# A change to a kernel

A Trainium2 kernel in raw Bass. Each change is traced through the code before it is run; then its result is given, and at the end why.

## The inputs

From the reference program:

~~~python
kernel_name = 'mk_adaln_ffn_d1_seqx_r8_3a8685'
~~~

The reference program's inputs, by name, type and shape:

~~~text
x: float32 [32, 32, 512]
itok_B_0_23: int32 [32]
L0_cond_W: float32 [512, 512]
L0_cond_b: float32 [512]
L0_cond_lora_As: float32 [32, 512, 16]
L0_cond_lora_Bs: float32 [32, 16, 512]
L0_ffn_router_w: float32 [512, 16]
L0_ffn_router_b: float32 [16]
L0_ffn_router_bias: float32 [16]
L0_ffn_ew1: float32 [16, 512, 128]
L0_ffn_eb1: float32 [16, 128]
L0_ffn_ew2: float32 [16, 512, 128]
L0_ffn_eb2: float32 [16, 128]
L0_ffn_ew3: float32 [16, 128, 512]
L0_ffn_eb3: float32 [16, 512]
L0_ffn_sw1: float32 [512, 256]
L0_ffn_sb1: float32 [256]
L0_ffn_sw2: float32 [512, 256]
L0_ffn_sb2: float32 [256]
L0_ffn_sw3: float32 [256, 512]
L0_ffn_sb3: float32 [512]
~~~

## The kernel

This version passes the check below. Parts that the changes do not touch are left out, as marked.

~~~python
from contextlib import ExitStack
import concourse.bass as bass
from concourse import mybir
F32 = mybir.dt.float32
F32R = mybir.dt.float32r
I32 = mybir.dt.int32
U32 = mybir.dt.uint32
BF16 = mybir.dt.bfloat16
ALU = mybir.AluOpType
ACT = mybir.ActivationFunctionType
AX = mybir.AxisListType
P = 128
SEQS, SEQ_LEN, DIM = 32, 32, 512
T = SEQS * SEQ_LEN
TILES = T // P
KC = DIM // P
SLOTS, RANK = 32, 16
LORA_SCALE = 32 / RANK
SEQ_PER_GROUP = P // RANK
COLS, QUARTER = 32, P // 32
GROUPS_L = SEQS * RANK // P
GT = T // GROUPS_L
E, INTER, SHARED = 16, 128, 256
GROUPS, PER_GROUP, LIM, K = 4, 4, 2, 2
PAIRS = 4
TOP = 8
BLOCKS = (K * T + E * (P - 1)) // P
FULL = K * T // P
BPAD = 32
W12 = KC * 2 * INTER
IC = SHARED // P
HALF = T // 2
XCHUNKS = GROUPS_L + 1
WARM_UP = 16
LOW_ON_PE = (5, 6, 7)
STACK = 96
BIG = 3.0e38
UNROLL = 4
AHEAD = UNROLL + 2
XT_RING = 4
EXPERTS_PER_LOAD = 4
ARENA_KIB = 180
LOOP_END = BLOCKS - BLOCKS % UNROLL
DRAINED = BLOCKS - LOOP_END
Y_RING = UNROLL
LOOP_AT, LEFT_AT, LOW_AT = range(BPAD, BPAD + 3)
STORED_AT, LOW_STORED_AT = BPAD + 4, BPAD + 4 + Y_RING
LOW_BLOCKS = (K * T - T) // P
UPPER_W12 = E // 2 * W12
assert E // 2 == TILES == 2 * GROUPS_L
assert K <= LIM and 2 * PAIRS == TILES and P == 1 << 7
assert LOOP_END == 28 and DRAINED == UNROLL - 1 == 3 and FULL % UNROLL == 0
def program(nc, x, xT, seq_slot, condWT, cond_b, lora, router_w, router_b, router_bias,
            w12, b12, w3, b3s, sw12, sb12, sw3, out):
    xt_rows = nc.dram_tensor("xt_rows", (T, DIM), F32, kind="Internal").ap()
    y_rows = nc.dram_tensor("y_rows", (K * T + BLOCKS * P, DIM), F32, kind="Internal").ap()
    with ExitStack() as ctx:
        def sb(name, shape, dt=F32):
            return ctx.enter_context(nc.sbuf_tensor(name, shape, dt))
        def sem(name):
            return ctx.enter_context(nc.semaphore(name))
        bank = [ctx.enter_context(nc.psum_tensor(f"bank{i}", [P, 512], F32)) for i in range(8)]
        rw_raw = sb("rw_raw", [P, KC, E])
        rw_split = sb("rw_split", [P, KC, 2, E], F32R)
        b3s_raw = sb("b3s_raw", [STACK, DIM])
        b3s_split = sb("b3s_split", [STACK, DIM], F32R)
        condb_sb = sb("condb_sb", [P, DIM])
        rbias_sb = sb("rbias_sb", [P, E])
        sb12_sb = sb("sb12_sb", [P, 2, IC])
        lh_at = -(-nc.sbuf_base // 32) * 32
        sb("lh_area", [P, 3 * GT])
        lhT_sb = nc.alloc_sbuf_tensor_at("lhT_sb", [P, GT], F32, offset=lh_at)
        lhT_split = (nc.alloc_sbuf_tensor_at("lhT_h", [P, GT], F32R, offset=lh_at + 4 * GT),
                     nc.alloc_sbuf_tensor_at("lhT_l", [P, GT], F32R, offset=lh_at + 8 * GT))
        gate = nc.alloc_sbuf_tensor_at("gate", [P, TILES, STACK], F32, offset=lh_at)
        arena_at = nc.sbuf_base
        sb("arena", [P, ARENA_KIB * 256])
        def at(kib, name, shape, dt=F32):
            return nc.alloc_sbuf_tensor_at(name, shape, dt, offset=arena_at + kib * 1024)
        xT_split = [(at(32 + 8 * g, f"xT_h{g}", [P, 2, KC, P], F32R), at(36 + 8 * g, f"xT_l{g}", [P, 2, KC, P], F32R))
                    for g in range(GROUPS_L)]
        w12_sb = at(0, "w12_sb", [P, E * W12])
        low_sb = at(0, "low_sb", [P, UPPER_W12 + TILES * DIM])
        high_sb = at(16, "high_sb", [P, TILES, DIM])
        diag = at(48, "diag", [P, len(LOW_ON_PE), P])
        condW_split = at(64, "condW_h", [P, KC, DIM], F32R), at(72, "condW_l", [P, KC, DIM], F32R)
        xT_raw = at(80, "xT_raw01", [P, 2, 2, KC, P])
        xT_raw2 = at(164, "xT_raw2", [P, 2, KC, P])
        condW_raw = at(88, "condW_raw", [P, KC, DIM])
        sw12_raw = at(88, "sw12_raw", [P, 2, KC, SHARED])
        w3_sb = at(64, "w3_sb", [P, E * DIM])
        xtT_split = [(at(96, "xtT_h0", [P, KC, HALF], F32R), at(104, "xtT_l0", [P, KC, HALF], F32R)),
                     (at(112, "xtT_h1", [P, KC, HALF], F32R), at(120, "xtT_l1", [P, KC, HALF], F32R))]
        b12_sb = at(96, "b12_sb", [P, E * 2 * INTER])
        x_sb = at(112, "x_sb", [P, TILES, DIM])
        sw12_split = at(128, "sw12_h", [P, 2, KC, SHARED], F32R), at(136, "sw12_l", [P, 2, KC, SHARED], F32R)
        xgT_sb = at(128, "xgT_sb", [P, 2, KC, P])
        y_ring = at(132, "y_ring01", [P, 2, DIM]), at(176, "y_ring23", [P, 2, DIM])
        pre_sb = at(136, "pre_sb", [P, 2, 2 * INTER])
        gl_sb = at(138, "gl_sb", [P, 2, INTER])
        h_sb = at(139, "h_sb", [P, 2, INTER])
        hT_sb = at(140, "hT_sb", [P, 2, P])
        sw3_raw = at(144, "sw3_raw", [P, IC, DIM])
# ... lines 104 to 115 left out
        sg_sb = at(176, "sg_sb", [P, 2, HALF])
        ident = sb("ident", [P, P])
        ones = sb("ones", [P, P])
        upper_b = sb("upper_b", [P, P], BF16)
# ... lines 120 to 141 left out
        pick = sb("pick", [P, TILES, K], U32)
        val = sb("val", [P, K, TILES])
        tmp = sb("tmp", [P, TILES, E])
        red = sb("red", [P, TILES])
        red2 = sb("red2", [P, TILES])
        sel = sb("sel", [P, K, TILES, E])
        chosen = sb("chosen", [P, TILES, E], BF16)
        gateT = sb("gateT", [STACK, T], F32R)
        padded_i = sb("padded_i", [P, E], I32)
        padded = sb("padded", [P, E], I32)
# ... lines 152 to 178 left out
        slot_no = sb("slot_no", [P, BPAD])
        seq_in, small_in, x_in, b12_in, sw3_in = (
            sem("seq_in"), sem("small_in"), sem("x_in"), sem("b12_in"), sem("sw3_in"))
        condW_in = [sem(f"condW_in{k}") for k in range(KC)]
        xT_in = [sem(f"xT_in{c}") for c in range(XCHUNKS)]
# ... lines 184 to 196 left out
        logits_done, shifted, exp_done, dve_step = sem("logits_done"), sem("shifted"), sem("exp_done"), sem("dve_step")
        chosen_ready, counts_done, ranks_done, onehots_ready, slots_done = (
            sem("chosen_ready"), sem("counts_done"), sem("ranks_done"), sem("onehots_ready"), sem("slots_done"))
        hs_hi, hs_done, sw3_hi, sw3_done = sem("hs_hi"), sem("hs_done"), sem("sw3_hi"), sem("sw3_done")
        b3s_in, b3s_hi, b3s_done, gate_ones = sem("b3s_in"), sem("b3s_hi"), sem("b3s_done"), sem("gate_ones")
        ahead_read, low_known, low_stored = sem("ahead_read"), sem("low_known"), sem("low_stored")
        left_ready, blk_hit_ready, blk_tok_ready, slot_row_ready = (
            sem("left_ready"), sem("blk_hit_ready"), sem("blk_tok_ready"), sem("slot_row_ready"))
        slot_tok_ready, eid_ready, gate_ready, gateT_done, gateT_copied = (
            sem("slot_tok_ready"), sem("eid_ready"), sem("gate_ready"), sem("gateT_done"), sem("gateT_copied"))
        sh_gate_done, sh_up_done, sh_silu, sh_hidden = (
            sem("sh_gate_done"), sem("sh_up_done"), sem("sh_silu"), sem("sh_hidden"))
        gathered = [sem(f"gathered{s}") for s in range(4)]
        xg_turned, xgT_copied, a_done, pre_ready, act_ready, h_ready = (
            sem("xg_turned"), sem("xgT_copied"), sem("a_done"), sem("pre_ready"), sem("act_ready"), sem("h_ready"))
        h_turned, hT_copied, y_done, y_copied = sem("h_turned"), sem("hT_copied"), sem("y_done"), sem("y_copied")
        y_scattered = [sem(f"y_scattered{s}") for s in range(Y_RING)]
        shared_done, acc_shared = sem("shared_done"), sem("acc_shared")
        diag_ready = sem("diag_ready")
        low_in = sem("low_in")
        high_in = [sem(f"high_in{n}") for n in range(TILES // 2)]
        acc_done, out_stored = sem("acc_done"), sem("out_stored")
        def xT_place(g):
            return xT_raw2 if g == 2 else xT_raw[:, g % 3]
        def xt_place(i):
            return xt_ring[i % XT_RING // 2][:, i % 2, :]
        def y_place(s):
            return y_ring[s % Y_RING // 2][:, s % 2, :]
        def stored(eng, at, least):
            return [eng.value_load(eid[0:1, at + s:at + s + 1], min_val=16 * least // Y_RING,
                                   max_val=16 * -(-BLOCKS // Y_RING)) for s in range(Y_RING)]
        def cond_bank(i):
            return bank[(0, 1, 7)[i % 3]]
        def hidden_bank(u, m):
            return bank[((7, 0), (2, 3), (1, 5), (7, 6))[u][m]]
        def shared_bank(i):
            return bank[(7, 0, 1, 2, 3, 4, 5, 6)[i]]
        def low_tiles(first, i, n=1):
            return low_sb[:, bass.ds(first + i * DIM, n * DIM)]
        def low_at(eng):
            return eng.value_load(eid[0:1, LOW_AT:LOW_AT + 1], min_val=0, max_val=UPPER_W12)
        def last_group(eng):
            return eng.value_load(eid[0:1, LOOP_AT:LOOP_AT + 1], min_val=FULL - UNROLL, max_val=LOOP_END - UNROLL)
        def blocks_left(eng):
            return eng.value_load(eid[0:1, LEFT_AT:LEFT_AT + 1], min_val=0, max_val=DRAINED)
        def each_group(eng, first, top, group):
            with eng.Fori(first, FULL, UNROLL) as b:
                group(b)
            with eng.If(top >= FULL):
                with eng.Fori(FULL, LOOP_END, UNROLL) as b:
                    with eng.If(b < top + UNROLL):
                        group(b)
        def drained(eng, left, drain):
            for n in range(1, DRAINED + 1):
                with eng.If(left == n):
                    drain(n)
        def load_experts(eng, first, last, w_sb, w):
            n, width = min(EXPERTS_PER_LOAD, last - first), w.shape[-1]
            for e in range(first, last, n):
                eng.dma_start(w_sb[:, e * width:(e + n) * width].rearrange("p (e c) -> p e c", e=n),
                              w[e:e + n].rearrange("e p c -> p e c")).then_inc(experts_in, 16)
        def xT_chunk(c):
            return (0, slice(c, c + 1)) if c < 2 else (c - 1, slice(0, 2))
        block = ctx.enter_context(nc.Block())
        @block.sync
        def _(sp):
            sp.dma_start(slot_i[:], seq_slot).then_inc(seq_in, 16)
            def load_xT(c):
                g, tiles = xT_chunk(c)
                if c == 4:
                    sp.wait_ge(xT_done, 2)
                    sp.wait_ge(lh_done, 1)
                sp.dma_start(xT_place(g)[:, tiles],
                             xT.rearrange("(g i) p k t -> g p i k t", i=2)[g][:, tiles]).then_inc(xT_in[c], 16)
# ... lines 271 to 297 left out
            for i in range(TILES):
                sp.wait_ge(y_copied, UNROLL + i)
                sp.dma_start(x_sb[:, i, :], x[i * P:(i + 1) * P, :]).then_inc(x_in, 16)
            by_tile = y_rows[0:K * T, :].rearrange("(k i p) d -> k p i d", k=K, p=P)
            sp.wait_ge(low_known, 1)
            first = low_at(sp)
            low_counts = stored(sp, LOW_STORED_AT, LOW_BLOCKS)
            counts = stored(sp, STORED_AT, FULL)
# ... lines 306 to 309 left out
            for n in range(TILES // 2):
                sp.dma_start(low_tiles(first, 2 * n, 2).rearrange("p (i d) -> p i d", i=2), by_tile[0][:, 2 * n:2 * n + 2]
                             ).then_inc(low_in, 16)
            for s in range(Y_RING):
                sp.wait_ge(y_scattered[s], counts[s])
# ... lines 315 to 318 left out
            for n in range(TILES):
                sp.wait_ge(acc_done, n + 1)
                sp.dma_start(out[n * P:(n + 1) * P, :], x_sb[:, n, :]).then_inc(out_stored, 16)
            sp.wait_ge(out_stored, 16 * TILES)
        @block.gpsimd
        def _(pool):
            pool.iota(part_i[:], pattern=[[0, 1]], base=0, channel_multiplier=1).then_inc(consts_ready, 1)
            pool.iota(cols_i[:], pattern=[[1, P]], base=0, channel_multiplier=0).then_inc(consts_ready, 1)
            pool.iota(slot_no_i[:], pattern=[[P, BPAD]], base=0, channel_multiplier=1).then_inc(consts_ready, 1)
            pool.memset(ident[:], 0.0).then_inc(pool_step, 1)
            pool.memset(lmask[:], LORA_SCALE).then_inc(pool_step, 1)
            pool.memset(ones[:], 1.0).then_inc(pool_step, 1)
            pool.memset(tri16[:], 1.0).then_inc(pool_step, 1)
            pool.memset(both[:], 0.0).then_inc(pool_step, 1)
            pool.wait_ge(pool_step, 5)
            pool.affine_select(out=ident[:], in_=ident[:], compare_op=ALU.not_equal, fill=1.0, base=0,
                               pattern=[[-1, P]], channel_multiplier=1).then_inc(consts_ready, 1)
            pool.affine_select(out=lmask[:], in_=lmask[:], compare_op=ALU.is_ge, fill=0.0, base=0,
# ... lines 337 to 342 left out
            pool.wait_ge(pool_step, 7)
            pool.tensor_tensor(lmask[:, 0:QUARTER], lmask[:, 0:QUARTER], lmask[:, QUARTER:], ALU.add).then_inc(consts_ready, 1)
            def gather_lora(g):
                if g >= 2:
                    pool.wait_ge(loraA_turned, g - 1)
                    pool.wait_ge(loraB_done, g - 1)
                pool.indirect_dma_start(lora_raw[:, g % 2, :], None, lora,
                                        bass.IndirectOffsetOnAxis(ap=lora_row[:, g:g + 1], axis=0)).then_inc(lora_in[g], 16)
# ... lines 351 to 376 left out
            def gather(b):
                if b >= 4:
                    pool.wait_ge(xg_turned, b - 3)
                pool.indirect_dma_start(xg_sb[:, b % 4, :], None, xt_rows,
                                        bass.IndirectOffsetOnAxis(ap=slot_tok[:, b:b + 1], axis=0)
                                        ).then_inc(gathered[b % 4], 16)
            def scatter(b):
                pool.wait_ge(y_copied, b + 1)
                pool.indirect_dma_start(y_rows, bass.IndirectOffsetOnAxis(ap=slot_row[:, b:b + 1], axis=0),
                                        y_place(b), None).then_inc(y_scattered[b % Y_RING], 16)
            def group(g):
                for b in range(g * UNROLL, (g + 1) * UNROLL):
                    if b + AHEAD < BPAD:
                        gather(b + AHEAD)
                    scatter(b)
            for b in range(AHEAD):
                gather(b)
            pool.wait_ge(slot_row_ready, 1)
            pool.wait_ge(eid_ready, 1)
            top = last_group(pool)
            for g in range(LOOP_END // UNROLL):
                if g * UNROLL < FULL:
                    group(g)
                else:
                    with pool.If(top >= g * UNROLL):
                        group(g)
            left = blocks_left(pool)
            for g in range(FULL // UNROLL, LOOP_END // UNROLL + 1):
                with pool.If(top == (g - 1) * UNROLL):
                    for n in range(DRAINED):
                        with pool.If(left > n):
                            scatter(g * UNROLL + n)
        @block.scalar
        def _(act):
            def hi_xT(c):
                g, tiles = xT_chunk(c)
                act.wait_ge(xT_in[c], 16)
                act.copy(xT_split[g][0][:, tiles], xT_place(g)[:, tiles]).then_inc(xT_hi, 1)
            def hi_condW(k):
                act.wait_ge(condW_in[k], 16)
                act.copy(condW_split[0][:, k, :], condW_raw[:, k, :]).then_inc(condW_hi, 1)
            def hi_lora(g):
                act.wait_ge(loraA_turned, g + 1)
                if g >= 2:
                    act.wait_ge(lh_done, g - 1)
                act.copy(loraA_sb[:, g % 2], bank[5][:].rearrange("p (k r) -> p k r", k=KC)).then_inc(loraA_copied, 1)
                if g >= 2:
                    act.wait_ge(cond_done, 2 * g - 2)
                act.copy(loraB_split[0][:, g % 2], lora_raw[:, g % 2, DIM:2 * DIM]).then_inc(loraB_hi, 1)
            def hi_lhT(g):
                act.wait_ge(lh_masked, g + 1)
                if g >= 1:
                    act.wait_ge(cond_done, 2 * g)
                act.copy(lhT_split[0][:, 0:P], lhT_sb[:, 0:P]).then_inc(lhT_hi, 1)
            def hi_xtT(i):
                act.wait_ge(xt_turned, i + 1)
                n, t = i * P // HALF, i * P % HALF
                act.copy(xtT_split[n][0][:, :, t:t + P],
                         bank[2 + i % 2][:].rearrange("p (k t) -> p k t", k=KC)).then_inc(xtT_hi, 1)
            def exps(q):
                tiles = slice(2 * q, 2 * q + 2)
                act.wait_ge(shifted, q + 1)
                act.activation(ex[:, tiles], lgs[:, tiles], ACT.Exp).then_inc(exp_done, 1)
            def copy_lgT(q):
                act.wait_ge(lgT_done, q + 1)
                act.activation(lgT[:], bank[6][0:2 * E, 0:2 * P], ACT.Identity, bias=rb_col[:, 0:1]).then_inc(lgT_copied, 1)
# ... lines 443 to 475 left out
            def gate_silu(u):
                act.wait_ge(sh_gate_done, u + 1)
                if u >= 2:
                    act.wait_ge(sh_hidden, u - 1)
                act.activation(sg_sb[:, u % 2, :], hidden_bank(u, 0)[:], ACT.Silu,
                               bias=sb12_sb[:, 0, u % IC:u % IC + 1]).then_inc(sh_silu, 1)
            def hi_hs(u):
                act.wait_ge(sh_hidden, u + 1)
                n, c = u // IC, u % IC
                act.copy(hsT_split[0][:, c, n * HALF:(n + 1) * HALF], hsT_sb[:, c, n * HALF:(n + 1) * HALF]).then_inc(hs_hi, 1)
# ... lines 486 to 495 left out
            act.wait_ge(b3s_in, 16)
            act.copy(b3s_split[:], b3s_raw[:]).then_inc(b3s_hi, 1)
            gate_silu(3)
            def copy_xgT(b, s):
                act.wait_ge(xg_turned, b + 1)
                act.copy(xgT_sb[:, s % 2], bank[s % 2][:].rearrange("p (k t) -> p k t", k=KC)).then_inc(xgT_copied, 1)
            def silu(b, s):
                act.wait_ge(pre_ready, b + 1)
                act.activation(gl_sb[:, s % 2, :], pre_sb[:, s % 2, 0:INTER], ACT.Silu).then_inc(act_ready, 1)
            def copy_hT(b, s):
                act.wait_ge(h_turned, b + 1)
                act.copy(hT_sb[:, s % 2, :], bank[4][:, 0:P]).then_inc(hT_copied, 1)
            def steps(b, s):
                copy_hT(b, s)
                copy_xgT(b + 2, s + 2)
                silu(b + 1, s + 1)
            act.wait_ge(sh_up_done, 2 * IC)
            copy_xgT(0, 0)
            copy_xgT(1, 1)
            for n in range(2):
                act.wait_ge(gateT_done, n + 1)
                act.copy(gateT[:, n * 512:(n + 1) * 512], bank[4 + n][0:STACK, :]).then_inc(gateT_copied, 1)
            silu(0, 0)
            hi_hs(3)
            act.wait_ge(eid_ready, 1)
            top = last_group(act)
            left = blocks_left(act)
            def group(b):
                for s in range(UNROLL):
                    steps(b + s, s)
            def drain(n):
                for s in range(n):
                    copy_hT(top + (UNROLL + s), s)
                    if s + 2 < n:
                        copy_xgT(top + (UNROLL + s + 2), s + 2)
                    if s + 1 < n:
                        silu(top + (UNROLL + s + 1), s + 1)
            each_group(act, 0, top, group)
            drained(act, left, drain)
            for n, i in enumerate(LOW_ON_PE):
                act.activation(diag[:, n, :], ident[:], ACT.Copy, scale=val[:, 0, i:i + 1]).then_inc(diag_ready, 1)
        @block.vector
        def _(dve):
            made = [0]
            def then(ins):
                made[0] += 1
                ins.then_inc(dve_step, 1)
                dve.wait_ge(dve_step, made[0])
            def over_tiles(ap, n=TILES):
                return ap.unsqueeze(1).to_broadcast([P, n, E])
            def over_experts(ap, n=TILES):
                return ap.unsqueeze(2).to_broadcast([P, n, E])
            dve.wait_ge(consts_ready, 3)
            then(dve.tensor_scalar(part16_i[:], part_i[:], RANK - 1, None, ALU.bitwise_and))
            then(dve.tensor_copy(part16[:], part16_i[:]))
            dve.wait_ge(seq_in, 16)
            then(dve.tensor_copy(slot_f[:], slot_i[:]))
            then(dve.tensor_scalar(slot_f2[:], slot_f[:], float(RANK), None, ALU.mult))
            dve.tensor_scalar(lora_row[:], slot_f2[:], part16[:, 0:1], None, ALU.add).then_inc(lora_row_ready, 1)
            then(dve.tensor_copy(cols[:], cols_i[:, 0:BPAD]))
            then(dve.tensor_copy(slot_no[:], slot_no_i[:]))
            then(dve.tensor_scalar(pair_row[:], slot_no[:, 0:K * TILES], float(-K * T), None, ALU.add))
            def rest(lo, whole, hi, made_sem):
                dve.tensor_tensor(lo, whole, hi.bitcast(F32), ALU.subtract).then_inc(made_sem, 1)
            def lo_condW(k):
                dve.wait_ge(condW_hi, k + 1)
                rest(condW_split[1][:, k, :], condW_raw[:, k, :], condW_split[0][:, k, :], condW_done)
            def lo_xT(c):
                g, tiles = xT_chunk(c)
                hi, lo = xT_split[g]
                dve.wait_ge(xT_hi, c + 1)
                rest(lo[:, tiles], xT_place(g)[:, tiles], hi[:, tiles], xT_done)
            def lo_lora(g):
                dve.wait_ge(loraB_hi, g + 1)
                rest(loraB_split[1][:, g % 2], lora_raw[:, g % 2, DIM:2 * DIM], loraB_split[0][:, g % 2], loraB_done)
            def mask_lh(g):
                dve.wait_ge(lh_done, g + 1)
                halves = "p (h t) -> p h t"
                dve.tensor_tensor(lhT_sb[:, 0:P].rearrange(halves, h=2),
                                  bank[4][:, 0:P // 2].unsqueeze(1).to_broadcast([P, 2, P // 2]),
                                  lmask[:, 0:QUARTER].rearrange("p q r -> p (q r)").rearrange(halves, h=2), ALU.mult
                                  ).then_inc(lh_masked, 1)
                dve.wait_ge(lhT_hi, g + 1)
                rest(lhT_split[1][:, 0:P], lhT_sb[:, 0:P], lhT_split[0][:, 0:P], lhT_done)
            def lo_xtT(i):
                dve.wait_ge(xtT_hi, i + 1)
                n, t = i * P // HALF, i * P % HALF
                rest(xtT_split[n][1][:, :, t:t + P], bank[2 + i % 2][:].rearrange("p (k t) -> p k t", k=KC),
                     xtT_split[n][0][:, :, t:t + P], xtT_done)
            lg = bank[6][:, 2 * P:3 * P].rearrange("p (i e) -> p i e", e=E)
            def shift_logits(q):
                tiles = slice(2 * q, 2 * q + 2)
                dve.wait_ge(logits_done, q + 1)
                then(dve.tensor_reduce(red[:, tiles], lg[:, tiles], AX.X, ALU.max))
                dve.tensor_tensor(lgs[:, tiles], lg[:, tiles], over_experts(red[:, tiles], 2), ALU.subtract).then_inc(shifted, 1)
            def choose(q):
                tiles = slice(2 * q, 2 * q + 2)
                dve.wait_ge(exp_done, q + 1)
                then(dve.tensor_reduce(red[:, tiles], ex[:, tiles], AX.X, ALU.add))
                then(dve.reciprocal(red2[:, tiles], red[:, tiles]))
                then(dve.tensor_tensor(tmp[:, tiles], ex[:, tiles], over_experts(red2[:, tiles], 2), ALU.mult))
                then(dve.tensor_tensor(sc[:, tiles], tmp[:, tiles], over_tiles(rbias_sb[:], 2), ALU.add))
                for i in range(2 * q, 2 * q + 2):
                    made[0] += 1
# ... lines 600 to 604 left out
                dve.wait_ge(dve_step, made[0])
                for k, order in enumerate((ALU.min, ALU.max)):
                    then(dve.tensor_tensor(pick[:, tiles, k], best_at[:, tiles, 0], best_at[:, tiles, 1], order))
                by_pick = [P, K, 2, E]
                then(dve.tensor_tensor(sel[:, :, tiles], pick[:, tiles].rearrange("p i k -> p k i").unsqueeze(3).to_broadcast(by_pick),
                                       cols_i[:, 0:E].unsqueeze(1).unsqueeze(1).to_broadcast(by_pick), ALU.is_equal))
                dve.tensor_tensor(chosen[:, tiles], sel[:, 0, tiles], sel[:, 1, tiles], ALU.add).then_inc(chosen_ready, 1)
            lo_condW(0)
            lo_xT(0)
# ... lines 614 to 624 left out
            for i in range(TILES):
                dve.wait_ge(cond_done, i + 1)
                if i >= XT_RING:
                    dve.wait_ge(xt_stored[i % XT_RING], 16 * (i // XT_RING))
                dve.tensor_tensor(xt_place(i), cond_bank(i)[:], condb_sb[:], ALU.add).then_inc(xt_ready, 1)
                if i in (3, 5, 7):
                    shift_logits((i - 3) // 2)
# ... lines 632 to 644 left out
            def hidden(u):
                dve.wait_ge(sh_up_done, u + 1)
                dve.wait_ge(sh_silu, u + 1)
                n, c = u // IC, u % IC
                dve.scalar_tensor_tensor(out=hsT_sb[:, c, n * HALF:(n + 1) * HALF], in0=hidden_bank(u, 1)[:],
                                         scalar=sb12_sb[:, 1, c:c + 1], in1=sg_sb[:, u % 2, :],
                                         op0=ALU.add, op1=ALU.mult).then_inc(sh_hidden, 1)
            dve.wait_ge(consts_ready, 8)
            choose(PAIRS - 2)
# ... lines 654 to 669 left out
            NJ = K * TILES
# ... lines 671 to 678 left out
            then(dve.tensor_reduce(val[:], sel_sc, AX.X, ALU.add))
            then(dve.tensor_tensor(sc[:], sel_sc[:, 0], sel_sc[:, 1], ALU.add))
            hidden(1)
            dve.wait_ge(slots_done, 1)
# ... lines 683 to 688 left out
            hidden(2)
            then(dve.tensor_tensor(ends[:], base[:], padded[:], ALU.add))
            then(dve.tensor_tensor(ecmp, ends[0:1, :].unsqueeze(1).to_broadcast([1, BPAD, E]),
                                   slot_no[0:1, 0:BPAD].unsqueeze(2).to_broadcast([1, BPAD, E]), ALU.is_le))
            then(dve.tensor_reduce(eid_f[:], ecmp, AX.X, ALU.add))
            then(dve.tensor_scalar(nused[:], ends[0:1, E - 1:E], 1.0 / P, None, ALU.mult))
            dve.tensor_scalar(eid[0:1, LEFT_AT:LEFT_AT + 1], nused[:], DRAINED, None, ALU.bitwise_and).then_inc(left_ready, 1)
# ... lines 696 to 700 left out
            dve.engine_nop().then_inc(eid_ready, 1)
            then(dve.tensor_scalar(slot_f32, slot_pair[:], float(K * T), None, ALU.add))
            then(dve.tensor_scalar(slot_empty, slot_pair[:], 0.0, None, ALU.is_equal))
            then(dve.tensor_tensor(slot_empty, slot_empty, slot_no[:], ALU.mult))
            then(dve.tensor_tensor(slot_row[:], slot_f32, slot_empty, ALU.add))
            dve.engine_nop().then_inc(slot_row_ready, 1)
            then(dve.tensor_scalar(slots_back[:], cols[0:1, 0:Y_RING], -1.0, float(Y_RING - 1), ALU.mult, ALU.add))
            then(dve.tensor_scalar(nused_f[:], ends[0:1, E - 1:E], 1.0 / P, None, ALU.mult))
            then(dve.tensor_scalar(low_base[:], padded[0:1, :], 0, None, ALU.is_gt))
# ... lines 710 to 713 left out
            then(dve.tensor_scalar(low_f[:], low_slots[:], 1.0 / P, None, ALU.mult))
            then(dve.tensor_scalar(stored_i[:, 0], slots_back[:], nused_f[:, 0:1], None, ALU.add))
            then(dve.tensor_scalar(stored_i[:, 1], slots_back[:], low_f[:, 0:1], None, ALU.add))
            dve.tensor_scalar(eid[0:1, STORED_AT:STORED_AT + 2 * Y_RING], stored_i[:].rearrange("p a s -> p (a s)"),
                              2, 4, ALU.arith_shift_right, ALU.logical_shift_left).then_inc(low_known, 1)
            hidden(3)
            dve.wait_ge(b12_in, 16)
            def add_bias(b, s):
                e = dve.value_load(eid[0:1, bass.ds(b, 1)], min_val=0, max_val=E - 1)
                dve.wait_ge(a_done, b + 1)
                dve.tensor_tensor(pre_sb[:, s % 2, :], bank[2 + s % 2][:, 0:2 * INTER],
                                  b12_sb[:, bass.ds(e * (2 * INTER), 2 * INTER)], ALU.add).then_inc(pre_ready, 1)
            def times_up(b, s):
                dve.wait_ge(act_ready, b + 1)
                dve.tensor_tensor(h_sb[:, s % 2, :], gl_sb[:, s % 2, :], pre_sb[:, s % 2, INTER:], ALU.mult).then_inc(h_ready, 1)
            def copy_y(b, s):
                dve.wait_ge(y_done, b + 1)
                if not (isinstance(b, int) and b < Y_RING):
                    dve.wait_ge(y_scattered[s % Y_RING], (b - s % Y_RING) * (16 // Y_RING))
                dve.tensor_copy(y_place(s), bank[5 + s % 2][:]).then_inc(y_copied, 1)
            add_bias(0, 0)
            times_up(0, 0)
            def rest_hs(u):
                dve.wait_ge(hs_hi, u + 1)
                n, c = u // IC, u % IC
                unit = (slice(None), c, slice(n * HALF, (n + 1) * HALF))
                rest(hsT_split[1][unit], hsT_sb[unit], hsT_split[0][unit], hs_done)
            def rest_sw3(c):
                dve.wait_ge(sw3_hi, 1)
                rest(sw3_split[1][:, c, :], sw3_raw[:, c, :], sw3_split[0][:, c, :], sw3_done)
            def rest_b3s():
                dve.wait_ge(b3s_hi, 1)
                dve.tensor_tensor(b3s_split[32:64, :], b3s_raw[32:64, :], b3s_split[32:64, :].bitcast(F32), ALU.subtract
                                  ).then_inc(b3s_done, 1)
            for b in range(2 * UNROLL):
# ... lines 749 to 761 left out
                    left = blocks_left(dve)
                if b == 6:
                    first = low_at(dve)
            def group(b):
                for s in range(UNROLL):
                    add_bias(b + (s + 1), s + 1)
                    times_up(b + (s + 1), s + 1)
                    copy_y(b + s, s)
            def drain(n):
                for s in range(n):
                    if s + 1 < n:
                        add_bias(top + (UNROLL + s + 1), s + 1)
                        times_up(top + (UNROLL + s + 1), s + 1)
                    copy_y(top + (UNROLL + s), s)
            each_group(dve, 2 * UNROLL, top, group)
            drained(dve, left, drain)
            dve.wait_ge(x_in, 16 * TILES)
            def add_shared(i, last=False):
                dve.wait_ge(shared_done, i + 1)
                ins = dve.tensor_tensor(x_sb[:, i, :], x_sb[:, i, :], shared_bank(i)[:], ALU.add)
                if last:
                    ins.then_inc(acc_done, 1)
                else:
                    ins.then_inc(acc_shared, 1)
                    dve.wait_ge(acc_shared, i + 1)
            def add_low(i):
                then(dve.scalar_tensor_tensor(out=x_sb[:, i, :], in0=low_tiles(first, i), scalar=val[:, 0, i:i + 1],
                                              in1=x_sb[:, i, :], op0=ALU.mult, op1=ALU.add))
            def add_high(i, last=True):
                dve.wait_ge(high_in[i // 2], 16)
                ins = dve.scalar_tensor_tensor(out=x_sb[:, i, :], in0=high_sb[:, i, :], scalar=val[:, 1, i:i + 1],
                                               in1=x_sb[:, i, :], op0=ALU.mult, op1=ALU.add)
                if last:
                    ins.then_inc(acc_done, 1)
                else:
                    then(ins)
            dve.wait_ge(low_in, 16 * TILES // 2)
            add_low(0)
            add_shared(0)
            add_low(1)
            add_low(2)
            add_shared(1)
            add_low(3)
            add_shared(2)
            add_low(4)
            add_shared(3)
            add_high(0)
            add_high(1)
            add_shared(4)
            add_high(2)
            add_high(3)
            add_shared(5)
            add_high(4)
            add_high(5)
            add_high(6, last=False)
            add_shared(6, last=True)
            add_high(7, last=False)
            add_shared(7, last=True)
        @block.tensor
        def _(pe):
            def product(out, a, b, start, stop):
                for n, (p, q) in enumerate(((0, 0), (0, 1), (1, 0))):
                    mm = pe.matmul(out, a[p], b[q], start=(start and n == 0), stop=(stop and n == 2))
                return mm
            def xT_tile(k, i):
                return [part[:, i % 2, k, :] for part in xT_split[i // 2]]
            def cond_w(i, first, last):
                if first == 0:
                    pe.wait_ge(xT_done, i + 1 if i < 2 else i // 2 + 2)
                    if i >= 3:
                        pe.wait_ge(xt_ready, i - 2)
                for k in range(first, last):
                    if i == 0:
                        pe.wait_ge(condW_done, k + 1)
                    product(cond_bank(i)[:], xT_tile(k, i), [part[:, k, :] for part in condW_split],
                            start=(k == 0), stop=False)
            def turn_lora(g):
                pe.wait_ge(lora_in[g], 16)
                for k in range(KC):
                    mm = pe.transpose(bank[5][:, k * P:(k + 1) * P], lora_raw[:, g % 2, k * P:(k + 1) * P], ident[:])
                mm.then_inc(loraA_turned, 1)
            def lora_h(g):
                pe.wait_ge(loraA_copied, g + 1)
                if g == 0:
                    pe.wait_ge(xT_in[0], 16)
                pe.wait_ge(xT_in[g + 1], 16)
                for k in range(KC):
                    for c in range(QUARTER):
                        cols, t = slice(c * COLS, (c + 1) * COLS), c % 2 * P // 2
                        mm = pe.matmul(bank[4][cols, 0:P // 2], loraA_sb[:, g % 2, k, cols],
                                       xT_place(g)[:, c // 2, k, t:t + P // 2], start=(k == 0), stop=(k == KC - 1))
                mm.then_inc(lh_done, 1)
            def cond_lora(g):
                pe.wait_ge(lhT_done, g + 1)
                pe.wait_ge(loraB_done, g + 1)
                for n, (p, q) in enumerate(((0, 0), (0, 1), (1, 0))):
                    for i in range(2 * g, 2 * g + 2):
                        rows = slice(i % 2 * P // 2, (i % 2 + 1) * P // 2)
                        mm = pe.matmul(cond_bank(i)[:], lhT_split[p][rows, 0:P], loraB_split[q][rows, g % 2, :],
                                       start=False, stop=(n == 2))
                        if n == 2:
                            mm.then_inc(cond_done, 1)
            def turn_xt(i):
                pe.wait_ge(xt_ready, i + 1)
                if i >= 2:
                    pe.wait_ge(xtT_done, i - 1)
                for k in range(KC):
                    mm = pe.transpose(bank[2 + i % 2][:, k * P:(k + 1) * P], xt_place(i)[:, k * P:(k + 1) * P], ident[:])
                mm.then_inc(xt_turned, 1)
            def logits_turned(q):
                pe.wait_ge(xtT_done, 2 * q + 2)
                if q >= 1:
                    pe.wait_ge(shifted, q)
                n, t = 2 * q * P // HALF, 2 * q * P % HALF
                for k in range(KC):
                    for part in range(2):
                        mm = pe.matmul(bank[6][0:2 * E, 0:2 * P], rw_split[:, k].rearrange("p m e -> p (m e)"),
                                       xtT_split[n][part][:, k, t:t + 2 * P],
                                       start=(k == 0 and part == 0), stop=(k == KC - 1 and part == 1))
                mm.then_inc(lgT_done, 1)
            def logits(q):
                if q == 0:
                    pe.wait_ge(pool_step, 9)
                pe.wait_ge(lgT_copied, q + 1)
                for i in range(2 * q, 2 * q + 2):
                    mm = pe.matmul(bank[6][:, 2 * P + i * E:2 * P + (i + 1) * E], lgT[:, (i % 2) * P:(i % 2 + 1) * P],
                                   both[0:2 * E, :], start=True, stop=True)
                mm.then_inc(logits_done, 1)
            def shared_up(u, parts=(0, 1), first=0, last=KC):
                n, c = u // IC, u % IC
                if u == 3 and first == 0 and parts[0] == 0:
                    pe.wait_ge(sh_hidden, 1)
                for m in parts:
                    if u == 3 and m == 1:
                        pe.wait_ge(slot_tok_ready, 1)
                    for k in range(first, last):
                        mm = product(hidden_bank(u, m)[:], [part[:, m, k, c * P:(c + 1) * P] for part in sw12_split],
                                     [part[:, k, :] for part in xtT_split[n]], start=(k == 0), stop=(k == KC - 1))
                    if last == KC:
                        mm.then_inc((sh_gate_done, sh_up_done)[m], 1)
            pe.wait_ge(consts_ready, 4)
            for _ in range(WARM_UP):
                pe.transpose(bank[7][:, 0:P], ident[:], ident[:])
            cond_w(0, 0, KC)
            cond_w(1, 0, KC)
# ... lines 907 to 945 left out
            mm.then_inc(counts_done, 1)
            pe.matmul(bank[4][:, 0:P], upper_b[:], chosen[:].rearrange("p i e -> p (i e)"), start=True, stop=False)
            for i in range(TILES - 1):
                n = TILES - 1 - i
                mm = pe.matmul(bank[4][:, (i + 1) * E:P], ones_b[:], chosen[:, i, :].unsqueeze(1).to_broadcast([P, n, E]),
                               start=False, stop=(i == TILES - 2))
            mm.then_inc(ranks_done, 1)
            shared_up(1, (1,))
# ... lines 954 to 965 left out
            def turn_xg(b, s):
                pe.wait_ge(gathered[s % 4], ((b - s % 4) + 4) * 4)
                for k in range(KC):
                    mm = pe.transpose(bank[s % 2][:, k * P:(k + 1) * P], xg_sb[:, s % 4, k * P:(k + 1) * P], ident[:])
                mm.then_inc(xg_turned, 1)
            def expert_of(b):
                return pe.value_load(eid[0:1, bass.ds(b, 1)], min_val=0, max_val=E - 1)
            def up(b, s, e, first, last):
                if first == 0:
                    pe.wait_ge(xgT_copied, b + 1)
                for k in range(first, last):
                    mm = pe.matmul(bank[2 + s % 2][:, 0:2 * INTER], xgT_sb[:, s % 2, k, :],
                                   w12_sb[:, bass.ds(e * W12 + k * 2 * INTER, 2 * INTER)],
                                   start=(k == 0), stop=(k == KC - 1))
                if last == KC:
                    mm.then_inc(a_done, 1)
            def turn_h(b, s):
                if isinstance(b, int) and b == 0:
                    pe.wait_ge(gateT_copied, 2)
                    pe.wait_ge(sh_hidden, 4)
                pe.wait_ge(h_ready, b + 1)
                pe.transpose(bank[4][:, 0:P], h_sb[:, s % 2, :], ident[:]).then_inc(h_turned, 1)
            def down(b, s):
                e = expert_of(b)
                pe.wait_ge(hT_copied, b + 1)
                if not (isinstance(b, int) and b < 2):
                    pe.wait_ge(y_copied, b - 1)
                pe.matmul(bank[5 + s % 2][:], hT_sb[:, s % 2, :], w3_sb[:, bass.ds(e * DIM, DIM)],
                          start=True, stop=True).then_inc(y_done, 1)
            def steps(b, s):
                e = expert_of(b + 1)
                up(b + 1, s + 1, e, 0, KC // 2)
                turn_h(b, s)
                turn_xg(b + 2, s + 2)
                up(b + 1, s + 1, e, KC // 2, KC)
                down(b, s)
            turn_xg(0, 0)
            shared_up(3, (1,), KC - 1, KC)
            pe.wait_ge(gate_ready, 1)
            pe.wait_ge(sh_hidden, 3)
            for i in range(TILES):
                mm = pe.transpose(bank[4 + i // 4][0:STACK, (i % 4) * P:(i % 4 + 1) * P], gate[:, i, :], ident[:])
                if i % 4 == 3:
                    mm.then_inc(gateT_done, 1)
            turn_xg(1, 1)
            pe.wait_ge(eid_ready, 1)
            pe.wait_ge(experts_in, 16 * ((E + E // 2) // EXPERTS_PER_LOAD + E // 2 // 2))
            e0 = expert_of(0)
            up(0, 0, e0, 0, KC)
            for b in range(UNROLL):
                steps(b, b)
                if b == 0:
                    top = last_group(pe)
                if b == 1:
                    left = blocks_left(pe)
                if b == 2:
                    pe.wait_ge(low_known, 1)
                    first = low_at(pe)
            def group(b):
                for s in range(UNROLL):
                    steps(b + s, s)
            def drain(n):
                for s in range(n):
                    b = top + (UNROLL + s)
                    if s + 1 < n:
                        e = expert_of(b + 1)
                        up(b + 1, s + 1, e, 0, KC // 2)
                    turn_h(b, s)
                    if s + 2 < n:
                        turn_xg(b + 2, s + 2)
                    if s + 1 < n:
                        up(b + 1, s + 1, e, KC // 2, KC)
                    down(b, s)
            each_group(pe, UNROLL, top, group)
            drained(pe, left, drain)
            pe.wait_ge(xgT_copied, top + (UNROLL + 2))
            pe.sem_inc(ahead_read, 1)
            pe.wait_ge(pre_ready, top + (UNROLL + 1))
            pe.sem_inc(ahead_read, 1)
            pe.wait_ge(ahead_read, 2)
            pe.wait_ge(sw3_done, IC)
            pe.wait_ge(hs_done, 2 * IC)
            pe.wait_ge(b3s_done, 1)
            for i in range(TILES):
                if shared_bank(i) in (bank[5], bank[6]):
                    pe.wait_ge(acc_shared, 1)
                for c in range(IC):
                    product(shared_bank(i)[:], [part[:, c, i * P:(i + 1) * P] for part in hsT_split],
                            [part[:, c, :] for part in sw3_split], start=(c == 0), stop=False)
                mm = pe.matmul(shared_bank(i)[:], gateT[:, i * P:(i + 1) * P], b3s_split[:], start=False,
                               stop=(i not in LOW_ON_PE))
                if i in LOW_ON_PE:
                    n = LOW_ON_PE.index(i)
                    pe.wait_ge(diag_ready, n + 1)
                    pe.wait_ge(low_in, 16 * TILES // 2)
                    mm = pe.matmul(shared_bank(i)[:], diag[:, n, :], low_tiles(first, i), start=False, stop=True)
                mm.then_inc(shared_done, 1)
def kernel(x, itok_B_0_23, L0_cond_W, L0_cond_b, L0_cond_lora_As, L0_cond_lora_Bs, L0_ffn_router_w,
           L0_ffn_router_b, L0_ffn_router_bias, L0_ffn_ew1, L0_ffn_eb1, L0_ffn_ew2, L0_ffn_eb2, L0_ffn_ew3,
           L0_ffn_eb3, L0_ffn_sw1, L0_ffn_sb1, L0_ffn_sw2, L0_ffn_sb2, L0_ffn_sw3, L0_ffn_sb3):
    import numpy as np
    import concourse.bacc as bacc
    from concourse.bass_utils import run_bass_kernel_spmd
    def chunks(w):
        w = np.asarray(w)
        return w.reshape(-1, P, w.shape[-1]).transpose(1, 0, 2)
    xf = np.asarray(x).reshape(T, DIM)
    w12 = np.concatenate([np.asarray(L0_ffn_ew1), np.asarray(L0_ffn_ew2)], axis=-1)
    w12 = w12.reshape(E, KC, P, 2 * INTER).transpose(0, 2, 1, 3).reshape(E, P, W12)
    b3s = np.concatenate([np.asarray(L0_ffn_eb3), np.asarray(L0_ffn_sb3)[None]], axis=0)
    b3s = np.tile(np.pad(b3s, ((0, 32 - E - 1), (0, 0))), (3, 1))
    laid = {
        "x": xf,
        "xT": xf.reshape(TILES, P, KC, P).transpose(0, 3, 2, 1),
        "seq_slot": np.repeat(np.asarray(itok_B_0_23), RANK).reshape(GROUPS_L, P).T,
        "condWT": np.asarray(L0_cond_W).T.reshape(KC, P, DIM),
        "cond_b": np.asarray(L0_cond_b),
        "lora": np.concatenate([np.asarray(L0_cond_lora_As).transpose(0, 2, 1),
                                np.asarray(L0_cond_lora_Bs)], axis=-1).reshape(SLOTS * RANK, 2 * DIM),
        "router_w": chunks(L0_ffn_router_w),
        "router_b": np.concatenate([np.asarray(L0_ffn_router_b), np.zeros(E, np.float32)])[:, None],
        "router_bias": np.asarray(L0_ffn_router_bias),
        "w12": w12,
        "b12": np.concatenate([np.asarray(L0_ffn_eb1), np.asarray(L0_ffn_eb2)], axis=-1).reshape(-1),
        "w3": np.asarray(L0_ffn_ew3),
        "b3s": b3s,
        "sw12": np.stack([chunks(L0_ffn_sw1), chunks(L0_ffn_sw2)], axis=1),
        "sb12": np.stack([np.asarray(L0_ffn_sb1).reshape(IC, P).T, np.asarray(L0_ffn_sb2).reshape(IC, P).T], axis=1),
        "sw3": chunks(L0_ffn_sw3),
    }
    nc = bacc.Bacc("TRN2", target_bir_lowering=False, num_devices=1)
    arrays, args = {}, []
    for name, a in laid.items():
        a = np.ascontiguousarray(a)
        arrays[f"in_{name}"] = a
        args.append(nc.dram_tensor(f"in_{name}", a.shape, mybir.dt.from_np(a.dtype), kind="ExternalInput").ap())
    args.append(nc.dram_tensor("out_0", (T, DIM), F32, kind="ExternalOutput").ap())
    program(nc, *args)
    r = run_bass_kernel_spmd(nc, [arrays], core_ids=[0])
    return r.results[0]["out_0"].reshape(SEQS, SEQ_LEN, DIM)
~~~

## The check

Each version is built for the chip and then run in the instruction-level simulator with its race detector on. The run must end, and the outputs must be finite and agree with the reference within bounds. A version can fail by a data race, a semaphore race, a deadlock, NaN or inf, wrong values, a read of memory that it has not written, or a refusal by the build. The simulator fills memory that was never written with NaN and refuses most reads of bytes that still belong to an earlier tile.

## Change 1, to the kernel above

~~~diff
--- before.py
+++ after.py
@@ -32,7 +32,7 @@
 HALF = T // 2
 XCHUNKS = GROUPS_L + 1
 WARM_UP = 16
-LOW_ON_PE = (5, 6, 7)
+LOW_ON_POOL = (3, 4, 5, 6, 7)
 STACK = 96
 BIG = 3.0e38
 UNROLL = 4
@@ -82,7 +82,6 @@
         w12_sb = at(0, "w12_sb", [P, E * W12])
         low_sb = at(0, "low_sb", [P, UPPER_W12 + TILES * DIM])
         high_sb = at(16, "high_sb", [P, TILES, DIM])
-        diag = at(48, "diag", [P, len(LOW_ON_PE), P])
         condW_split = at(64, "condW_h", [P, KC, DIM], F32R), at(72, "condW_l", [P, KC, DIM], F32R)
         xT_raw = at(80, "xT_raw01", [P, 2, 2, KC, P])
         xT_raw2 = at(164, "xT_raw2", [P, 2, KC, P])
@@ -212,7 +211,7 @@
         h_turned, hT_copied, y_done, y_copied = sem("h_turned"), sem("hT_copied"), sem("y_done"), sem("y_copied")
         y_scattered = [sem(f"y_scattered{s}") for s in range(Y_RING)]
         shared_done, acc_shared = sem("shared_done"), sem("acc_shared")
-        diag_ready = sem("diag_ready")
+        low_scaled, low_added = sem("low_scaled"), sem("low_added")
         low_in = sem("low_in")
         high_in = [sem(f"high_in{n}") for n in range(TILES // 2)]
         acc_done, out_stored = sem("acc_done"), sem("out_stored")
@@ -394,6 +393,8 @@
             pool.wait_ge(slot_row_ready, 1)
             pool.wait_ge(eid_ready, 1)
             top = last_group(pool)
+            pool.wait_ge(low_known, 1)
+            first = low_at(pool)
             for g in range(LOOP_END // UNROLL):
                 if g * UNROLL < FULL:
                     group(g)
@@ -406,6 +407,10 @@
                     for n in range(DRAINED):
                         with pool.If(left > n):
                             scatter(g * UNROLL + n)
+            pool.wait_ge(x_in, 16 * TILES)
+            for n, i in enumerate(LOW_ON_POOL):
+                pool.wait_ge(low_scaled, n + 1)
+                pool.tensor_tensor(x_sb[:, i, :], x_sb[:, i, :], low_tiles(first, i), ALU.add).then_inc(low_added, 1)
         @block.scalar
         def _(act):
             def hi_xT(c):
@@ -520,6 +525,8 @@
             act.wait_ge(eid_ready, 1)
             top = last_group(act)
             left = blocks_left(act)
+            act.wait_ge(low_known, 1)
+            first = low_at(act)
             def group(b):
                 for s in range(UNROLL):
                     steps(b + s, s)
@@ -532,8 +539,9 @@
                         silu(top + (UNROLL + s + 1), s + 1)
             each_group(act, 0, top, group)
             drained(act, left, drain)
-            for n, i in enumerate(LOW_ON_PE):
-                act.activation(diag[:, n, :], ident[:], ACT.Copy, scale=val[:, 0, i:i + 1]).then_inc(diag_ready, 1)
+            act.wait_ge(low_in, 16 * TILES // 2)
+            for i in LOW_ON_POOL:
+                act.activation(low_tiles(first, i), low_tiles(first, i), ACT.Copy, scale=val[:, 0, i:i + 1]).then_inc(low_scaled, 1)
         @block.vector
         def _(dve):
             made = [0]
@@ -777,6 +785,8 @@
             drained(dve, left, drain)
             dve.wait_ge(x_in, 16 * TILES)
             def add_shared(i, last=False):
+                if i in LOW_ON_POOL:
+                    dve.wait_ge(low_added, LOW_ON_POOL.index(i) + 1)
                 dve.wait_ge(shared_done, i + 1)
                 ins = dve.tensor_tensor(x_sb[:, i, :], x_sb[:, i, :], shared_bank(i)[:], ALU.add)
                 if last:
@@ -796,25 +806,20 @@
                 else:
                     then(ins)
             dve.wait_ge(low_in, 16 * TILES // 2)
-            add_low(0)
-            add_shared(0)
-            add_low(1)
-            add_low(2)
-            add_shared(1)
-            add_low(3)
-            add_shared(2)
-            add_low(4)
+            for i in range(3):
+                add_low(i)
+                add_shared(i)
             add_shared(3)
+            add_shared(4)
             add_high(0)
             add_high(1)
-            add_shared(4)
+            add_shared(5)
             add_high(2)
             add_high(3)
-            add_shared(5)
+            add_shared(6)
             add_high(4)
             add_high(5)
-            add_high(6, last=False)
-            add_shared(6, last=True)
+            add_high(6)
             add_high(7, last=False)
             add_shared(7, last=True)
         @block.tensor
@@ -1018,9 +1023,6 @@
                     top = last_group(pe)
                 if b == 1:
                     left = blocks_left(pe)
-                if b == 2:
-                    pe.wait_ge(low_known, 1)
-                    first = low_at(pe)
             def group(b):
                 for s in range(UNROLL):
                     steps(b + s, s)
@@ -1052,14 +1054,8 @@
                 for c in range(IC):
                     product(shared_bank(i)[:], [part[:, c, i * P:(i + 1) * P] for part in hsT_split],
                             [part[:, c, :] for part in sw3_split], start=(c == 0), stop=False)
-                mm = pe.matmul(shared_bank(i)[:], gateT[:, i * P:(i + 1) * P], b3s_split[:], start=False,
-                               stop=(i not in LOW_ON_PE))
-                if i in LOW_ON_PE:
-                    n = LOW_ON_PE.index(i)
-                    pe.wait_ge(diag_ready, n + 1)
-                    pe.wait_ge(low_in, 16 * TILES // 2)
-                    mm = pe.matmul(shared_bank(i)[:], diag[:, n, :], low_tiles(first, i), start=False, stop=True)
-                mm.then_inc(shared_done, 1)
+                pe.matmul(shared_bank(i)[:], gateT[:, i * P:(i + 1) * P], b3s_split[:], start=False, stop=True
+                          ).then_inc(shared_done, 1)
 def kernel(x, itok_B_0_23, L0_cond_W, L0_cond_b, L0_cond_lora_As, L0_cond_lora_Bs, L0_ffn_router_w,
            L0_ffn_router_b, L0_ffn_router_bias, L0_ffn_ew1, L0_ffn_eb1, L0_ffn_ew2, L0_ffn_eb2, L0_ffn_ew3,
            L0_ffn_eb3, L0_ffn_sw1, L0_ffn_sb1, L0_ffn_sw2, L0_ffn_sb2, L0_ffn_sw3, L0_ffn_sb3):
~~~

### Trace

1. The diff, hunk by hunk.
 - Constants: `LOW_ON_PE = (5, 6, 7)` becomes `LOW_ON_POOL = (3, 4, 5, 6, 7)`.
 - Memory: `diag` (48 KiB into the arena) goes.
 - Semaphores: `diag_ready` goes; `low_scaled` and `low_added` come.
 - Pool, early: `pool.wait_ge(low_known, 1)` and `first = low_at(pool)` before the scatter groups.
 - Pool, tail: waits on `x_in` and `low_scaled`, then adds `low_tiles(first, i)` into `x_sb[:, i, :]` and increments `low_added`.
 - Scalar, early: wait on `low_known` and load of `first`.
 - Scalar, tail: wait on `low_in`, then in-place scaling of `low_tiles(first, i)` by `val[:, 0, i:i + 1]`.
 - Vector: `add_shared` waits on `low_added` for tiles 3 to 7; the order of the final adds changes.
 - Tensor: the `low_known` wait, its `first`, the `diag` matmul and its two waits go; the `b3s_split` matmul now stops every group.

2. Can the early Pool wait deadlock? Before it, Pool issues `gather(0)` to `gather(5)`; the last two wait for `xg_turned` 1 and 2. Tensor's `turn_xg(1, 1)` follows `pe.wait_ge(sh_hidden, 3)`, met by `hidden(2)`. Vector issues `hidden(2)` before the instruction with `.then_inc(low_known, 1)`. From `hidden(2)` to that increment the printed Vector lines wait only on Vector's own steps; lines 696 to 700 and 710 to 713 are left out and unchanged. No Pool scatter is needed for `low_known`, because the first `copy_y` comes later. The early wait closes.

3. Can the early Scalar wait deadlock? Scalar has already run `hi_hs(3)`, which waits for `sh_hidden` 4. That value comes from `hidden(3)`, which Vector issues after the `low_known` instruction. The new wait is on something already issued. `low_at` reads `eid[0:1, LOW_AT:LOW_AT + 1]`, the same cell that `sp` reads after the same wait. The Pool copy of the load has the same wait in front.

4. Where does `low_tiles(first, i)` lie? `UPPER_W12` is 8 * 1024 = 8192 floats, 32 KiB. With `first` 0 the eight tiles fill 0 to 16 KiB; with 8192 they fill 32 to 48 KiB. `high_sb` fills 16 to 32 KiB, so the in-place scaling does not touch it. `x_sb` at 112 KiB is 8 * 512 * 4 = 16 KiB, ending at 128. No overlap.

5. Is the scaling ordered after the load? Four DMAs add 16 each to `low_in`, 64 in all; `16 * TILES // 2` is 64, so all have landed. Scalar writes tiles 3 to 7. Vector's `add_low` now reads only tiles 0, 1 and 2. Tensor no longer reads any low tile. The scaled bytes are read only by Pool, after `low_scaled` n + 1. `low_scaled` has one producer and rises 1, 2, 3, 4, 5.

6. Is the Pool add legal? Its operands are all SBUF fp32, in `x_sb` and `low_sb`. The Trainium skill's PSUM page bars GpSimd from PSUM only. Its own GPSIMD page warns about Pool instructions reading what another core wrote in the preceding Pool instruction. Each add here touches a different tile index, and partitions map straight through, so that warning does not bite. `x_in` at 128 covers the eight loads of `x_sb`.

7. The removed Tensor waits. `low_known` at b == 2 only guarded `first`, which Tensor no longer uses. `turn_h(0, 0)` already waits for `sh_hidden` 4, later than `low_known` in Vector's order. The removed `diag_ready` and `low_in` waits guarded operands of the removed matmul. Vector has its own `low_in` wait before `add_low(0)`. For i = 6 and 7, banks 5 and 6 still wait for `acc_shared` 1, issued by `add_shared(0)` after all `copy_y`. `stop=True` now falls on the last matmul of each group.

8. The Vector counts. `add_shared` runs for 0, 1, 2, 3, 4, 5, 6 with increments of `acc_shared` and waits for i + 1 = 1 to 7: in order. `acc_done` comes from `add_high(0)` to `add_high(6)` and then `add_shared(7, last=True)`: eight increments in tile order, matching `sp.wait_ge(acc_done, n + 1)`.

9. Tile 3 in `x_sb`. Pool's first add (n = 0) reads and writes `x_sb[:, 3, :]` and raises `low_added` to 1. `add_shared(3)` waits `low_added` 1, adds, waits `acc_shared` 4. `add_high(3)` comes afterwards. Pool then Vector: ordered.

10. Middle trip, tile 5: `add_shared(5)` waits for `low_added` 3, and `add_high(5)` is issued after it. Ordered. Tile 6: `add_shared(6)` waits for `low_added` 4, then `add_high(6)`. Ordered.

11. Last trip, tile 7. The order here is the opposite: `add_high(7, last=False)` then `add_shared(7, last=True)`. The `low_added` wait sits inside `add_shared`, so `dve.wait_ge(low_added, 5)` comes after `add_high(7)`. Does something else order `add_high(7)` after Pool's fifth add? Its body waits only `dve.wait_ge(high_in[i // 2], 16)`, that is `high_in[3]`. The greatest `low_added` value Vector has waited for by then is 4, from `add_shared(6)`.

12. Could `high_in[3]` carry that order? It is raised by a load on `sp`, issued after waits on `y_scattered`. Lines 315 to 318 are left out, but they are unchanged, and `low_added` is a new semaphore awaited only in `add_shared`. `sp`'s waits on `acc_done` follow and come from Vector. Pool's scatters precede its adds, so their completions say nothing of the adds. `shared_done` comes from Tensor, which waits for neither `low_scaled` nor `low_added`. The first four Pool adds say nothing of the fifth's completion.

13. The conflict is therefore real: Pool's n = 4 instruction reads and writes `x_sb[:, 7, :]`, while Vector's `add_high(7)` reads and writes the same bytes as `in1` and `out`. Neither waits for the other. Pool waits only for `x_in` and `low_scaled` 5, never for Vector. If they overlap, one addition can be lost; even when Pool happens to be early, no semaphore orders the pair. The accesses occur unconditionally, whatever the routing.

14. Weighing. Early waits, places in SBUF, PSUM groups and counts of the new semaphores hold as printed, and no deadlock was found. The one fault is `x_sb[:, 7, :]`, unordered on every schedule between Pool's last add and `add_high(7, last=False)`. Wrong values in tile 7 are possible but depend on timing; the missing order is certain, and the race detector is on. The forecast is a data race on `x_sb`.

Verdict before the run: it fails with a data race (chance of passing: 4 in 100).

### Result

The version failed with a data race.

~~~text
RaceCondition: Single-core race (core 0)
READ(x_sb_76) without proper synchronization with prior op WRITE(x_sb_76) which is Pool instruction #75, but this READ is only synchronized with Pool instructions through #74.
Prior Instruction I-804 :  PL TensorTensor out=[dt.float32@x_sb_76_set+3584:[[4096, 128], [1, 512]]] in=[dt.float32@x_sb_76_set+3584:[[4096, 128], [1, 512]], dt.float32@low_sb_62_set:R[Pool_tmp_809][[12288, 128], [1, 512]]] op=AluOpType.add  update:S[low_added]++1
Current Instruction I-2127 : DVE TensorScalarPtr wait:S[high_in3]>=16 out=[dt.float32@x_sb_76_set+3584:[[4096, 128], [1, 512]]] in=[dt.float32@high_sb_63_set+3584:[[4096, 128], [1, 512]], dt.float32@val_set+15:[[16, 128], [1, 1]], dt.float32@x_sb_76_set+3584:[[4096, 128], [1, 512]]] op0=AluOpType.mult reverse0=False op1=AluOpType.add reverse1=False apply_transpose=False is_tensor_scalar_addr=False is_scalar_tensor_tensor=True is_tensor_tensor_scan=False negate_second_output=False  update:S[dve_step]++1
~~~

## Trying a fix

Steps 11 to 13 found this fault. The prior write is Pool #75, the n = 4 add into `x_sb[:, 7, :]` (offset 3584 = 7 * 512); the reader is `add_high(7, last=False)`, which waits on `high_in3` alone, while Vector has seen Pool only through #74. Vector must wait for `low_added` 5 before that read, not merely before `add_shared(7, last=True)`.

~~~diff
--- before.py
+++ after.py
@@ -821,4 +821,5 @@
             add_high(5)
             add_high(6)
+            dve.wait_ge(low_added, len(LOW_ON_POOL))
             add_high(7, last=False)
             add_shared(7, last=True)
~~~

The new wait for 5 puts Pool's last add before both Vector accesses to tile 7; tiles 3 to 6 already have their waits. The later wait for 5 in `add_shared(7, last=True)` is then already met. No count changes, and Pool and Scalar wait for nothing that Vector issues after this point, so no cycle arises. What remains is a second fault hidden by the first, perhaps around `low_sb` or left-out lines, which seems unlikely. Chance of passing: 91 in 100.

The patched version passed the check.

The run confirms that one wait for `low_added` 5 before `add_high(7, last=False)` cures the race; the patched version was not run on a chip. The wait orders only what has to be ordered. The possible overlap of Pool's last add with `add_high(7)` goes, and it was never allowed. The repeated wait inside `add_shared(7, last=True)` is now redundant. Calling `add_shared(7)` before `add_high(7)`, with `last` swapped, is another place to mend, not run here.

## Why change 1 failed

The rule is in the code: where two engines read and write the same bytes, a wait has to put one engine's access after the completion of the other's. The Trainium skill's architecture page says that engines run in parallel and that unsynchronised access to the same memory is a real hazard. A chip could therefore lose either addition when the two overlap (not run). Before the change every add into `x_sb` was on Vector, ordered by Vector's own waits on `dve_step` and `acc_shared`, and tile 7's low part reached PSUM through Tensor.

The trace in hindsight. Step 11 decided it, and step 12 ruled out the other routes by which the order could have come.

Step 13 is false in "Pool waits only for `x_in` and `low_scaled` 5, never for Vector". Pool also waits for `low_scaled` 1 to 4, and earlier for Vector's `low_known` and `y_copied`. None of these orders Pool's fifth add against `add_high(7)`, so the finding stands.

Steps 2 and 12 leaned on left-out but unchanged lines. The patched version keeps the early waits, the Pool adds and the reordered sums, so its pass settles for the check the doubts about deadlock, operands and counts.

To carry over. When one term of an in-place sum moves to another engine, check for each tile that every access to that accumulator by the first engine either follows a wait for the moved add's completion or is itself waited for before that add, especially where the last tile calls the helpers in a different order.
